# A change to a kernel

A Trainium2 kernel in raw Bass. Each change is traced through the code before it is run; then its result is given, and at the end why.

## The inputs

From the reference program:

~~~python
kernel_name = 'mk_perceiver_d1_seqx_r2_6fbb17'
~~~

The reference program's inputs, by name, type and shape:

~~~text
x: float32 [4, 128, 512]
ctx_1024: float32 [4, 2048, 512]
L0_xattn_w_proj: float32 [512, 512]
L0_xattn_b_proj: float32 [512]
L0_attn_norm_w: float32 [512]
L0_attn_W_in: float32 [512, 192]
L0_attn_b_in: float32 [192]
L0_attn_W_x: float32 [64, 64]
L0_attn_b_x: float32 [64]
L0_attn_W_dt: float32 [64, 64]
L0_attn_b_dt: float32 [64]
L0_attn_W_out: float32 [64, 512]
L0_attn_b_out: float32 [512]
L0_ffn_gate_w: float32 [8, 512]
L0_ffn_gate_bias: float32 [8]
L0_ffn_w1: float32 [8, 512, 512]
L0_ffn_w3: float32 [8, 512, 512]
L0_ffn_w2: float32 [8, 512, 512]
L0_ffn_sw1: float32 [1024, 512]
L0_ffn_sw3: float32 [1024, 512]
L0_ffn_sw2: float32 [512, 1024]
~~~

## The kernel

This version passes the check below. Parts that the changes do not touch are left out, as marked.

~~~python
import concourse.bass as bass
from concourse import mybir
import numpy as np
F32 = mybir.dt.float32
I32 = mybir.dt.int32
F16 = mybir.dt.float16
U32 = mybir.dt.uint32
ALU = mybir.AluOpType
ACT = mybir.ActivationFunctionType
AX = mybir.AxisListType
P = 128
B = 4
D = 512
C = D // P
S = 2048
J = S // P
HD = 32
HG = P // HD
G = B * C
T = B * P
ST = 64
E = 8
K_TOP = 2
HS = J // 2
MB = HG * HG
KS = 3 * HD
KM = KS + 2
SC = float(HD) ** -0.5
EPS = 1e-5
WS = 16.0
NB = K_TOP * T // P + E - 1
NV = NB - E
STAGES = ([("shared", 0, it) for it in range(C)] + [("shared", 1, 0)] + [("block", k, 0) for k in range(NB)]
          + [("shared", 1, it) for it in range(1, C)])
FRONT = C + 1
STAGE_OF = {(kind, a, it): n for n, (kind, a, it) in enumerate(STAGES)}
def stage_of_block(k):
    return STAGE_OF["block", k, 0]
def seq_of_block(k):
    return 1 if k == 0 else k + 2
def seq_of_stage(n):
    kind, a, _ = STAGES[n]
    return seq_of_block(a) if kind == "block" else 2 * a
def home_of(q):
    return {0: 0, 1: 1, 2: 2}.get(q, (q - 1) % 2)
def splits_at(n):
    kind, k, it = STAGES[n]
    if kind == "shared":
        return {0: [(1, 0), (1, 1)], 1: [(1, 2), (2, 0)], 2: [(2, 2), (2, 1)], 3: [(3, 0)],
                4: [(3, 1), (3, 2)]}.get(n, [])
    return ([(seq_of_block(k + 1), m) for m in (1, 2) if 0 < k < NB - 1]
            + [(seq_of_block(k + 2), 0) for _ in range(1) if k + 2 < NB])
def build_program(nc, t, out):
    sb = nc.alloc_sbuf_tensor
    scoped = []
    def temp(name, shape, dt):
        h = nc.sbuf_tensor(name, shape, dt)
        scoped.append(h)
        return h.__enter__()
    x = sb("x_tok", [P, B, D], F32)
    xn = sb("xn", [P, B, D], F32)
    big = sb("ao_wproj", [P, 2 * B, D], F32)
    ao = big[:, 0:B, :].rearrange("p b (c n) -> p (b c) n", c=C)
    wproj = big[:, B:2 * B, :]
    yg = big
    xr = wproj.bitcast(F16)
    win = sb("win", [P, C, 4 * ST], F32)
    normw = sb("normw", [P, C], F32)
    biases = sb("biases", [P, 2, D], F32)
    bproj, bout, zero = biases[:, 0, :], biases[:, 1, :], biases[:, 0, :]
    wx = sb("wx", [P, 2 * ST], F32)
    wout = sb("wout", [P, D], F32)
    cols = sb("cols", [P, 4], F32)
    eps = sb("eps", [P, 2], F32)
    gwt = sb("gwt", [P, C, E], F32)
    gbias = sb("gbias", [P, B, E], F32)
    iota = sb("iota", [P, E], F32)
    starts = sb("slot_starts", [P, E], F32)
    upper = sb("upper", [P, P], F32)
    one = sb("one", [P, P], F32)
    trih = sb("trih", [P, 2, P], F16)
    idf = sb("idf", [P, P], F32)
    idh = sb("idh", [P, P], F16)
    wst = sb("wst", [P, 2, 3, C, D], F32)
    mv = sb("mv", [P, B, 2], F32)
    st6 = sb("st6", [P, B, 6], F32)
    lnv = sb("lnv", [P, 4, B], F32)
    gwh = sb("gwh", [P, C, 2 * E], F16)
    lgs = sb("lgs", [P, 6, B, E], F32)
    top = sb("top", [P, B, 8], F32)
    topi = sb("topi", [P, B, 8], U32)
    topf = sb("topf", [P, B, 8], F32)
    r1 = sb("r1", [P, 3, B], F32)
    oneh = sb("oneh", [P, K_TOP, B, E], F32)
    selh = sb("selh", [P, B, E], F16)
    rk = sb("rk", [P, 4, B, E], F32)
    ex = sb("ex", [P, 6, E], F32)
    exb = sb("exb", [P, NV, E], F32)
    exo = sb("exo", [P, NV], F32)
    exi = sb("exi", [P, NV], I32)
    posf = sb("posf", [P, K_TOP, B], F32)
    posu = sb("posu", [P, K_TOP, B], U32)
    gk = sb("gk", [P, K_TOP, B], F32)
    kt = temp("kt", [P, 2, HG, S // 4], F32)
    kh = temp("kh", [P, 2, HG, S // 4], F16)
    kl = temp("kl", [P, 2, HG, S // 4], F16)
    kstk = temp("kstk", [KM, 2, HG, S], F16)
    v = temp("v", [P, 2, J, P], F32)
    pt = temp("pt", [P, 4, 2, HG, P], F32)
    ps2 = temp("ps2", [P, 4, HG, P], F32)
    xs = temp("xs", [P, 2, HG, KM], F16)
    q1 = temp("q1", [KS, 2, HG, P], F16)
    q2 = temp("q2", [KM, 2, HG, P], F16)
    mx = temp("mx", [P, HG, HG], F32)
    negm = temp("negm", [P, HG, 2], F32)
    rden = temp("rden", [P, P], F32)
    ones = temp("ones", [P, HD], F32)
    for h in reversed(scoped):
        h.__exit__(None, None, None)
    scoped.clear()
    ws = temp("ws", [P, 3, 2, 3, C, D], F16)
    xh = temp("xh", [P, C, T], F16)
    xl = temp("xl", [P, C, T], F16)
    xt = temp("xt", [P, 2, 2 * C, P], F16)
    hf = temp("hf", [P, 2, T], F32)
    hh = temp("hh", [P, 2, T], F16)
    hl = temp("hl", [P, 2, T], F16)
    x1 = temp("x1", [P, B, D], F32)
    x2 = temp("x2", [P, B, D], F32)
    for h in reversed(scoped):
        h.__exit__(None, None, None)
    scoped.clear()
    temp("first_slot", [P, 2 * 3 * C * D], F16)
    hn = temp("scan_hn", [P, B, D], F32)
    hnT = temp("scan_hnT", [P, C, T], F32)
    uz = temp("scan_uz", [P, T], F32)
    sg = temp("scan_sg", [P, T], F32)
    ut = temp("scan_ut", [P, T], F32)
    dt_ = temp("scan_dt", [P, T], F32)
    aa = temp("scan_a", [P, T], F32)
    bb = temp("scan_b", [P, T], F32)
    hsn = temp("scan_h", [P, T], F32)
    yst = temp("scan_y", [P, T], F16)
    wo = temp("scan_wo", [P, 2, D], F16)
    for h in reversed(scoped):
        h.__exit__(None, None, None)
    scoped.clear()
    xs_rows = nc.dram_tensor("xs_rows", (NB * P, 2 * D), F16, kind="Internal").ap()
    ys_rows = nc.dram_tensor("ys_rows", (NB * P, D), F32, kind="Internal").ap()
    xg, ye = x[:, 0:3, :].bitcast(F16), xn[:, 0:2, :]
    sil = win[:, :, :].rearrange("p (h c) n -> p h (c n)", h=2)
    bank = nc.alloc_psum_tensor("bank", [P, 8, 512], F32)
    def half_bank(n):
        return bank[:, n, :].bitcast(F16)
    sem = nc.alloc_semaphore
    consts = sem("consts_loaded")
# ... lines 157 to 226 left out
    xs_zero = sem("slot_rows_zeroed")
    xs_in = sem("tokens_scattered")
    xr_hi = sem("token_rows_high")
    xr_lo = sem("token_rows_low")
# ... lines 231 to 234 left out
    y_st = [sem("block_out_stored_0"), sem("block_out_stored_1")]
    yg_in = [sem(f"expert_rows_gathered_{b}") for b in range(B)]
    eps_set = sem("eps_set")
    wo_hi = sem("w_out_high")
    wo_lo = sem("w_out_low")
    w_hi = [sem(f"w{m}_hi") for m in range(3)]
    w_lo = [sem(f"w{m}_lo") for m in range(3)]
    a_ready = sem("up_gate_ready")
    b_ready = sem("up_value_ready")
    sil_done = sem("silu_done")
    mul_done = sem("mul_done")
    h_hi = sem("h_hi")
    h_lo = sem("h_lo")
    down_done = sem("down_done")
    y_ready = sem("mixture_ready")
    x3_done = sem("x3_done")
    stored = sem("stored")
    MAXIMA = (range(4, 8), range(8, 13), range(13, MB), range(0, 4))
    def block_of(k):
        h, k = divmod(k, 2 * HG)
        return k // 2, 2 * h + k % 2
    def queries_of(j):
        q = xn[:, :, :].rearrange("p b (c n) -> p (b c) n", c=C)[:, j, :].rearrange("p (a d) -> p a d", a=HG)
        return q, xs[:, j % 2, :, :]
    def maxima_in(i, p):
        j = i + 1 + p // 3
        return [(j, k) for k in MAXIMA[p] if j < G]
    def scores_in(i, p):
        return [n for n in (HS * i + 2 * p + 2, HS * i + 2 * p + 3) if n < HS * G]
    CONSTS = [(wproj[:, :, :], "wproj"), (win[:, :, :], "win"), (normw[:, :], "normw"), (bproj[:, :], "bproj"),
              (bout[:, :], "bout"), (wx[:, :], "wx"), (wout[:, :], "wout"), (cols[:, :], "cols"),
              (gwt[:, :, :], "gwt"), (gbias[:, :, :], "gbias"), (iota[:, :], "iota"), (idf[:, :], "idf")]
    block = nc.Block()
    blk = block.__enter__()
    @blk.sync
    def _(sp):
        def load_k(j):
            if j >= 2:
                sp.wait_ge(split_lo, j - 1)
            sp.dma_start(kt[:, j % 2, :, :], t["keysT"][j]).then_inc(kt_in[j % 2], 16)
        def load_v(j):
            if j >= 2:
                sp.wait_ge(pv_done, HS * (j - 1))
            sp.dma_start(v[:, j % 2, :, :], t["vals"][j]).then_inc(v_in[j % 2], 16)
        def copies(j, h, src, rows):
            for row in rows:
                for q in (2 * h, 2 * h + 1):
                    sp.dma_start(kstk[row:row + HD, j % 2, :, q * S // 4:(q + 1) * S // 4],
                                 src[q * HD:(q + 1) * HD, j % 2, :, :]).then_inc(k_rep[j % 2][h], 16)
        def stack(j, h):
            sp.wait_ge(split_lo, j + 1)
            if j >= 2:
                sp.wait_ge(st_done, HS * (j - 2) + HS // 2 * (h + 1))
            copies(j, h, kh, (0, 2 * HD))
            copies(j, h, kl, (HD,))
        sp.dma_start(x[:, 0, :], t["x"][:, 0, :]).then_inc(x0_in, 16)
        load_k(0)
        sp.dma_start(idh[:, :], t["idh"]).then_inc(id_in, 16)
        sp.dma_start(kstk[KS:KM, :, :, :], t["ones"]).then_inc(id_in, 16)
        sp.dma_start(x[:, 1:B, :], t["x"][:, 1:B, :]).then_inc(x_in, 16)
        load_k(1)
        sp.wait_ge(split_hi, 2)
        copies(0, 0, kh, (0, 2 * HD))
        sp.wait_ge(lo_dve, 1)
        sp.wait_ge(split_lo, 1)
        copies(0, 0, kl, (HD,))
        stack(0, 1)
        stack(1, 0)
        load_k(2)
        load_v(0)
        stack(1, 1)
        load_k(3)
        for i in range(G):
            if i + 4 < G:
                load_k(i + 4)
            if i + 1 < G:
                load_v(i + 1)
            if i + 2 < G:
                stack(i + 2, 0)
                stack(i + 2, 1)
            if i == G - 3:
                for dst, name in CONSTS:
                    sp.dma_start(dst, t[name]).then_inc(consts, 16)
            if i == G - 2:
                for u in range(2):
                    for m in range(3):
                        sp.dma_start(wst[:, u, m, :, :], t["ffw"][2 * u, m]).then_inc(w_in[u][m], 16)
        sp.wait_ge(zero_set, 1)
        for k in range(NB):
            sp.dma_start(xs_rows[k * P:(k + 1) * P, :], zero[:, :].bitcast(F16)).then_inc(xs_zero, 16)
        def load_w(q, m, expert):
            sp.wait_ge(w_lo[m], q - 1)
            sp.dma_start(wst[:, q % 2, m, :, :], t["ffw"][expert, m]).then_inc(w_in[q % 2][m], 16)
        for m in range(3):
            load_w(2, m, 1)
        for m in range(3):
            load_w(3, m, 3)
        for k, m in ((2, 0), (2, 2), (2, 1), (3, 0), (3, 1), (3, 2), (4, 0)):
            load_w(seq_of_block(k), m, 2 + k)
        sp.wait_ge(ove_ready, 1)
        over = [sp.value_load(exi[0:1, j:j + 1], min_val=0, max_val=E - 1) for j in range(NV)]
        def expert_of(k):
            return 2 + k if k < E else over[k - E] + 2
        for k in range(4, NB):
            load_w(seq_of_block(k), 1, expert_of(k))
            load_w(seq_of_block(k), 2, expert_of(k))
            if k + 1 < NB:
                load_w(seq_of_block(k + 1), 0, expert_of(k + 1))
        for b in range(B):
            sp.wait_ge(x3_done, b + 1)
            sp.dma_start(out[b], x1[:, b, :]).then_inc(stored, 16)
        sp.wait_ge(stored, 16 * B)
    NC = 16 * len(CONSTS)
    @blk.scalar
    def _(act):
        def split_keys(j, h):
            heads = slice(h * HG // 2, (h + 1) * HG // 2)
            if h == 0:
                act.wait_ge(kt_in[j % 2], 16 * (j // 2 + 1))
                if j >= 2:
                    for half in range(2):
                        act.wait_ge(k_rep[j % 2][half], 16 * 6 * (j // 2))
            act.activation(kh[:, j % 2, heads, :].rearrange("p a s -> p (a s)"),
                           kt[:, j % 2, heads, :].rearrange("p a s -> p (a s)"), ACT.Copy).then_inc(split_hi, 1)
        def root(ready, count, b0, b1):
            act.wait_ge(ready, count)
            act.activation(lnv[:, 0, b0:b1], mv[:, b0:b1, 1], ACT.Sqrt, bias=eps[:, 0:1]).then_inc(roots, 1)
        def take_queries(j):
            act.wait_ge(qT_ready, j + 1)
            if j >= 2:
                act.wait_ge(m_ready, MB * (j - 1))
            act.activation(q1[:, j % 2, :, :], half_bank(6 + (j + 1) % 2)[0:KS, 512:1024]
                           .rearrange("k (a t) -> k a t", a=HG), ACT.Copy).then_inc(q1_done, 1)
        def take_shifted(j):
            act.wait_ge(sh_ready, j + 1)
            if j >= 2:
                act.wait_ge(st_done, HS * (j - 1))
            act.activation(q2[:, j % 2, :, :], half_bank(6 + j % 2)[0:KM, 512:1024]
                           .rearrange("k (a t) -> k a t", a=HG), ACT.Copy).then_inc(q2_done, 1)
        def queries_high(j):
            q, z = queries_of(j)
            act.wait_ge(xn_done, j // C + 1)
            if j >= 2:
                act.wait_ge(sh_ready, j - 1)
            act.activation(z[:, :, 0:2 * HD].rearrange("p a (r d) -> p a r d", r=2),
                           q.unsqueeze(2).broadcast_to([P, HG, 2, HD]), ACT.Copy).then_inc(xs_hi, 1)
        def exponent(n):
            act.wait_ge(st_done, n + 1)
            if n >= 4:
                act.wait_ge(pv_done, n - 3)
                act.wait_ge(add_done, n - 3)
            act.activation(pt[:, n % 4, :, :, :].rearrange("p j a t -> p (j a t)"),
                           bank[:, 2 * (n % 2):2 * (n % 2) + 2, :].rearrange("p j n -> p (j n)"),
                           ACT.Exp, scale=SC).then_inc(exp_done, 1)
        for h in range(2):
            split_keys(0, h)
        act.wait_ge(eps_set, 2)
        root(ln1_var, 1, 0, 1)
        queries_high(0)
        queries_high(1)
        for h in range(2):
            split_keys(1, h)
        root(ln1_var, B, 1, B)
        take_queries(0)
        take_queries(1)
        for h in range(2):
            split_keys(2, h)
        take_shifted(0)
        exponent(0)
        exponent(1)
        queries_high(2)
        for i in range(G):
            for p in range(HS // 2):
                for n in scores_in(i, p):
                    exponent(n)
                if p == 1 and i + 2 < G:
                    take_queries(i + 2)
                if p < 2 and i + 3 < G:
                    split_keys(i + 3, p)
                if p == 2 and i + 1 < G:
                    take_shifted(i + 1)
                if p == 3 and i + 3 < G:
                    queries_high(i + 3)
        def split_first(m):
            act.wait_ge(w_in[0][m], 16)
            act.activation(ws[:, 0, 0, m, :, :].rearrange("p c n -> p (c n)"),
                           wst[:, 0, m, :, :].rearrange("p c n -> p (c n)"), ACT.Copy, scale=WS).then_inc(w_hi[m], 1)
        def split_high(q, m):
            act.wait_ge(w_in[q % 2][m], 16 * (q // 2 + 1))
            if q >= 3:
                before = C - 1 if q == 3 else stage_of_block(q - 4)
                act.wait_ge((a_ready, b_ready, down_done)[m], before + 1)
            act.activation(ws[:, home_of(q), 0, m, :, :].rearrange("p c n -> p (c n)"),
                           wst[:, q % 2, m, :, :].rearrange("p c n -> p (c n)"), ACT.Copy, scale=WS)\
                .then_inc(w_hi[m], 1)
        def copy_high(b):
            act.wait_ge(h3T_ready, b + 1)
            act.activation(xh[:, :, b * P:(b + 1) * P], bank[:, b, :].rearrange("p (c n) -> p c n", c=C),
                           ACT.Copy).then_inc(xh_done, 1)
        def copy_normed(b):
            act.wait_ge(hnT_ready, b + 1)
            act.activation(hnT[:, :, b * P:(b + 1) * P], bank[:, 4 + b, :].rearrange("p (c n) -> p c n", c=C),
                           ACT.Copy).then_inc(hnT_act, 1)
# ... lines 438 to 446 left out
        act.wait_ge(consts, NC)
        act.activation(wo[:, 0, :], wout[:, :], ACT.Copy, scale=WS).then_inc(wo_hi, 1)
        copy_normed(B - 1)
        split_first(1)
# ... lines 451 to 468 left out
        def silu(n):
            act.wait_ge(a_ready, n + 1)
            if n >= 2:
                act.wait_ge(mul_done, n - 1)
            act.activation(sil[:, n % 2, :], bank[:, 6 if n == 1 else 4, :], ACT.Silu, scale=1.0 / WS)\
                .then_inc(sil_done, 1)
        def hidden_high(n):
            act.wait_ge(mul_done, n + 1)
            if n >= 2:
                act.wait_ge(down_done, n - 1)
            act.activation(hh[:, n % 2, :], hf[:, n % 2, :], ACT.Copy).then_inc(h_hi, 1)
        def copy_out(k):
            act.wait_ge(down_done, stage_of_block(k) + 1)
            if k >= 2:
                act.wait_ge(y_st[k % 2], 16 * (k // 2))
            act.activation(ye[:, k % 2, :], bank[:, 7, :], ACT.Copy, scale=1.0 / WS).then_inc(ye_done, 1)
        for n, (kind, k, it) in enumerate(STAGES):
            todo = splits_at(n)
            silu(n)
            for q, m in todo[:1]:
                split_high(q, m)
            hidden_high(n)
            if n > 0 and STAGES[n - 1][0] == "block":
                copy_out(STAGES[n - 1][1])
            for q, m in todo[1:]:
                split_high(q, m)
    @blk.gpsimd
    def _(pool):
        def split_keys(j, a):
            if a % 2 == 0:
                pool.wait_ge(split_hi, 2 * j + a // 2 + 1)
            low = pool.tensor_tensor(kl[:, j % 2, a, :], kt[:, j % 2, a, :], kh[:, j % 2, a, :], ALU.subtract)
            if a == HG - 1:
                low.then_inc(split_lo, 1)
# ... lines 503 to 507 left out
        def queries_low(j):
            q, z = queries_of(j)
            pool.wait_ge(xs_hi, j + 1)
            pool.tensor_tensor(z[:, :, 2 * HD:KS], q, z[:, :, 0:HD], ALU.subtract).then_inc(xs_lo, 1)
# ... lines 512 to 519 left out
        def pair_sum(n):
            pool.wait_ge(exp_done, n + 1)
            if n >= 4:
                pool.wait_ge(den_done, n - 3)
            pool.tensor_tensor(ps2[:, n % 4, :, :], pt[:, n % 4, 0, :, :], pt[:, n % 4, 1, :, :], ALU.add)\
                .then_inc(add_done, 1)
        def add_bias():
            pool.wait_ge(xn_done, B)
            pool.wait_ge(consts, NC)
            for b in range(B):
                pool.tensor_tensor(x[:, b, :], x[:, b, :], bproj[:, :], ALU.add).then_inc(xb_done, 1)
        for i in range(G):
            for hs in range(HS):
# ... lines 533 to 541 left out
        for b in range(B):
            pool.wait_ge(x1_done, b + 1)
            pool.tensor_tensor(x2[:, b, :], x1[:, b, :], bout[:, :], ALU.add).then_inc(x1b_done, 1)
        for b in range(B):
            pool.wait_ge(h_done, b + 1)
            pool.wait_ge(x1b_done, b + 1)
            pool.tensor_tensor(x2[:, b, :], x2[:, b, :], xn[:, b, :], ALU.add).then_inc(x2p_done, 1)
        for b in range(B):
            pool.wait_ge(xr_hi, b + 1)
            pool.tensor_tensor(xr[:, b, D:2 * D], xn[:, b, :], xr[:, b, 0:D], ALU.subtract).then_inc(xr_lo, 1)
        def load_x(k):
            if k >= 3:
                pool.wait_ge(xt_ready, k - 2)
            pool.dma_start(xg[:, k % 3, :], xs_rows[k * P:(k + 1) * P, :]).then_inc(xg_in[k % 3], 16)
        def store_y(k):
            pool.wait_ge(ye_done, k + 1)
            pool.dma_start(ys_rows[k * P:(k + 1) * P, :], ye[:, k % 2, :]).then_inc(y_st[k % 2], 16)
        pool.wait_ge(pos_ready, 1)
        pool.wait_ge(xs_zero, 16 * NB)
        pool.wait_ge(xr_lo, B)
        for b in range(B):
            for k in range(K_TOP):
                pool.indirect_dma_start(xs_rows, bass.IndirectOffsetOnAxis(posu[:, k, b:b + 1], 0), xr[:, b, :], None)\
                    .then_inc(xs_in, 16)
        pool.wait_ge(xs_in, 16 * K_TOP * B)
        for k in range(3):
            load_x(k)
        for k in range(NB):
            if k + 3 < NB:
                load_x(k + 3)
            if k > 0:
                store_y(k - 1)
        store_y(NB - 1)
        for k in range(2):
            pool.wait_ge(y_st[k], 16 * ((NB + 1 - k) // 2))
        for b in range(B):
            for k in range(K_TOP):
                pool.indirect_dma_start(yg[:, K_TOP * b + k, :], None, ys_rows,
                                        bass.IndirectOffsetOnAxis(posu[:, k, b:b + 1], 0)).then_inc(yg_in[b], 16)
    @blk.vector
    def _(dve):
        links = [0]
        def link(ins):
            links[0] += 1
            ins.then_inc(chain, 1)
            dve.wait_ge(chain, links[0])
        def stats(src, b, done):
            link(dve.bn_stats(st6[:, b, :], src[:, b, :]))
            dve.bn_aggr(mv[:, b, :], st6[:, b, :]).then_inc(done, 1)
        def take_max(j, k):
            a, q = block_of(k)
            dve.wait_ge(m_ready, MB * j + k + 1)
            dve.tensor_reduce(mx[:, a, q:q + 1], bank[:, 4 + k % 2, :], AX.X, ALU.max).then_inc(m_taken, 1)
        def shift(j):
            dve.wait_ge(m_taken, MB * (j + 1))
            z = xs[:, j % 2, :, :]
            dve.tensor_reduce(z[:, :, KS:KS + 1], mx[:, :, :], AX.X, ALU.max, negate=True).then_inc(mx_step, 1)
            dve.tensor_reduce(negm[:, :, 0:1], mx[:, :, :], AX.X, ALU.max, negate=True).then_inc(mx_step, 1)
            dve.wait_ge(mx_step, 4 * j + 1)
            dve.tensor_reduce(negm[:, :, 1:2], z[:, :, KS:KS + 1], AX.X, ALU.max, negate=True).then_inc(mx_step, 1)
            dve.wait_ge(mx_step, 4 * j + 3)
            with nc.allow_low_precision(reason="the sum of two terms is exact and rounded once"):
                dve.tensor_reduce(z[:, :, KS + 1:KM], negm[:, :, :], AX.X, ALU.add).then_inc(mx_step, 1)
        def invert(i):
            dve.wait_ge(den_done, HS * (i + 1))
            if i > 0:
                dve.wait_ge(o_free, i)
            dve.reciprocal(rden[:, :], bank[:, 6 + i % 2, P:2 * P]).then_inc(o_rd, 1)
        def divide(i):
            dve.wait_ge(o_rd, i + 1)
            dve.tensor_tensor(ao[:, i, :], bank[:, 6 + i % 2, 0:P], rden[:, :], ALU.mult).then_inc(o_free, 1)
        def first_norm(b0, b1):
            for b in range(b0, b1):
                stats(x, b, ln1_var)
        def first_normed(b0, b1):
            link(dve.reciprocal(lnv[:, 2, b0:b1], lnv[:, 0, b0:b1]))
            for b in range(b0, b1):
                dve.tensor_scalar(xn[:, b, :], x[:, b, :], mv[:, b, 0:1], lnv[:, 2, b:b + 1], ALU.subtract,
                                  ALU.mult).then_inc(xn_done, 1)
        dve.wait_ge(x0_in, 16)
        first_norm(0, 1)
# ... lines 623 to 637 left out
        def scale_win():
            dve.wait_ge(consts, NC)
            for c in range(C):
                dve.tensor_scalar(win[:, c, :], win[:, c, :], normw[:, c:c + 1], None, ALU.mult)\
                    .then_inc(win_done, 1)
        for i in range(G):
# ... lines 644 to 655 left out
        def split_low(q, m):
            dve.wait_ge(w_hi[m], q + 1)
            dve.scalar_tensor_tensor(ws[:, home_of(q), 1, m, :, :].rearrange("p c n -> p (c n)"),
                                     wst[:, q % 2, m, :, :].rearrange("p c n -> p (c n)"), WS,
                                     ws[:, home_of(q), 0, m, :, :].rearrange("p c n -> p (c n)"),
                                     ALU.mult, ALU.subtract).then_inc(w_lo[m], 1)
        dve.wait_ge(xb_done, B)
        for b in range(B):
            dve.wait_ge(proj_done, b + 1)
            dve.tensor_tensor(x1[:, b, :], bank[:, b, :], x[:, b, :], ALU.add).then_inc(x1_done, 1)
            dve.wait_ge(x1_done, b + 1)
            stats(x1, b, ln2_var)
            dve.wait_ge(roots, 4 + 2 * b)
            link(dve.reciprocal(lnv[:, 2:4, b:b + 1], lnv[:, 0:2, b:b + 1]))
            dve.tensor_scalar(hn[:, b, :], x1[:, b, :], mv[:, b, 0:1], lnv[:, 3, b:b + 1], ALU.subtract, ALU.mult)\
                .then_inc(hn_done, 1)
            dve.tensor_scalar(xn[:, b, :], x1[:, b, :], mv[:, b, 0:1], lnv[:, 2, b:b + 1], ALU.subtract, ALU.mult)\
                .then_inc(h_done, 1)
        dve.wait_ge(one_set, 2)
        dve.tensor_scalar(starts[:, :], iota[:, :], float(P), None, ALU.mult)
        link(dve.tensor_tensor_scan(upper[:, :], one[:, :], idf[:, :], 0.0, ALU.mult, ALU.add))
        dve.tensor_tensor(trih[:, 0, :], upper[:, :], idf[:, :], ALU.subtract).then_inc(tri_done, 1)
        dve.wait_ge(wo_hi, 1)
        dve.scalar_tensor_tensor(wo[:, 1, :], wout[:, :], WS, wo[:, 0, :], ALU.mult, ALU.subtract).then_inc(wo_lo, 1)
        link(dve.tensor_copy(gwh[:, :, 0:E], gwt[:, :, :]))
        dve.tensor_tensor(gwh[:, :, E:2 * E], gwt[:, :, :], gwh[:, :, 0:E], ALU.subtract).then_inc(gw_split, 1)
        split_low(0, 0)
        split_low(0, 1)
        dve.wait_ge(dt_done, 1)
        link(dve.tensor_scalar(aa[:, :], dt_[:, :], -1.0, 1.0, ALU.mult, ALU.add))
        dve.wait_ge(ut_done, 1)
        link(dve.tensor_tensor(bb[:, :], dt_[:, :], ut[:, :], ALU.mult))
        for b in range(B):
            part = slice(b * P, (b + 1) * P)
            scan = dve.tensor_tensor_scan(hsn[:, part], aa[:, part], bb[:, part], 0.0, ALU.mult, ALU.add)
        link(scan)
        dve.wait_ge(sg_done, 1)
        for n in range(2):
            part = slice(n * T // 2, (n + 1) * T // 2)
            dve.tensor_tensor(yst[:, part], hsn[:, part], sg[:, part], ALU.mult)
            link(dve.tensor_tensor(aa[:, part], hsn[:, part], sg[:, part], ALU.mult))
            dve.tensor_tensor(yst[ST:2 * ST, part], aa[ST:2 * ST, part], yst[ST:2 * ST, part], ALU.subtract)\
                .then_inc(y_done, 1)
        def third_norm(b):
            dve.wait_ge(roots, 11 + b)
            link(dve.reciprocal(lnv[:, 2, b:b + 1], lnv[:, 0, b:b + 1]))
            dve.tensor_scalar(xn[:, b, :], x2[:, b, :], mv[:, b, 0:1], lnv[:, 2, b:b + 1], ALU.subtract,
                              ALU.mult).then_inc(h3_done, 1)
        def split_tokens(b):
            dve.wait_ge(xh_done, b + 1)
            dve.tensor_tensor(xl[:, :, b * P:(b + 1) * P], bank[:, b, :].rearrange("p (c n) -> p c n", c=C),
                              xh[:, :, b * P:(b + 1) * P], ALU.subtract).then_inc(xl_done, 1)
        for b in range(B):
            dve.wait_ge(scan_out, b + 1)
            dve.wait_ge(x2p_done, b + 1)
            dve.scalar_tensor_tensor(x2[:, b, :], bank[:, 4 + b, :], 1.0 / WS, x2[:, b, :], ALU.mult, ALU.add)\
                .then_inc(x2_done, 1)
            dve.wait_ge(x2_done, b + 1)
            stats(x2, b, ln3_var)
            if b > 0:
                third_norm(b - 1)
            if b > 1:
                split_tokens(b - 2)
        third_norm(B - 1)
        split_tokens(B - 2)
        split_tokens(B - 1)
        split_low(0, 2)
        dve.wait_ge(log_ready, 1)
        lg = bank[:, 0, 0:B * E].rearrange("p (b e) -> p b e", b=B)
        def over_e(col):
            return r1[:, col, :].unsqueeze(2).broadcast_to([P, B, E])
        link(dve.tensor_reduce(r1[:, 0, :], lg, AX.X, ALU.max))
        dve.tensor_tensor(lgs[:, 0, :, :], lg, over_e(0), ALU.subtract).then_inc(log_sub, 1)
        def choose_experts():
            dve.wait_ge(log_exp, 1)
            link(dve.tensor_reduce(r1[:, 1, :], lgs[:, 1, :, :], AX.X, ALU.add))
            link(dve.reciprocal(r1[:, 2, :], r1[:, 1, :]))
            link(dve.tensor_tensor(lgs[:, 2, :, :], lgs[:, 1, :, :], over_e(2), ALU.mult))
            link(dve.tensor_tensor(lgs[:, 3, :, :], lgs[:, 2, :, :], gbias[:, :, :], ALU.add))
            for b in range(B):
                link(dve.max(top[:, b, :], lgs[:, 3, b, :]))
                link(dve.max_index(topi[:, b, :], top[:, b, :], lgs[:, 3, b, :]))
            link(dve.tensor_copy(topf[:, :, :], topi[:, :, :]))
            for k in range(K_TOP):
                last = dve.tensor_tensor(oneh[:, k, :, :], iota[:, :].unsqueeze(1).broadcast_to([P, B, E]),
                                         topf[:, :, k:k + 1].broadcast_to([P, B, E]), ALU.is_equal)
            link(last)
            dve.tensor_tensor(selh[:, :, :], oneh[:, 0, :, :], oneh[:, 1, :, :], ALU.add).then_inc(sel_done, 1)
        def place_tokens():
            ranks = bank[:, 1, 0:B * E].rearrange("p (b e) -> p b e", b=B)
            total = bank[:, 1, B * E:(B + 1) * E]
            limits, order = starts[:, 1:4], iota[:, 0:NV]
            def per_token(row):
                return row.unsqueeze(1).broadcast_to([P, B, E])
            dve.wait_ge(rank_ready, 1)
            link(dve.tensor_tensor(ex[:, 0:3, :], total.unsqueeze(1).broadcast_to([P, 3, E]),
                                   limits.unsqueeze(2).broadcast_to([P, 3, E]), ALU.is_gt))
            link(dve.tensor_reduce(ex[:, 3, :], ex[:, 0:3, :].rearrange("p j e -> p e j"), AX.X, ALU.add))
            dve.tensor_scalar(rk[:, 1, :, :], ranks, float(P), None, ALU.is_ge)
            link(dve.tensor_tensor_scan(ex[:, 4, :], one[:, 0:E], ex[:, 3, :], 0.0, ALU.mult, ALU.add))
            link(dve.tensor_tensor(ex[:, 5, :], ex[:, 4, :], ex[:, 3, :], ALU.subtract))
            link(dve.tensor_scalar(ex[:, 5, :], ex[:, 5, :], float(P), float((E - 1) * P), ALU.mult, ALU.add))
            link(dve.tensor_tensor(ex[:, 5, :], ex[:, 5, :], starts[:, :], ALU.subtract))
            dve.tensor_tensor(rk[:, 0, :, :], ranks, per_token(starts[:, :]), ALU.add)
            link(dve.tensor_tensor(rk[:, 1, :, :], rk[:, 1, :, :], per_token(ex[:, 5, :]), ALU.mult))
            link(dve.tensor_tensor(rk[:, 0, :, :], rk[:, 0, :, :], rk[:, 1, :, :], ALU.add))
            for k in range(K_TOP):
                last = dve.tensor_tensor(rk[:, 2 + k, :, :], rk[:, 0, :, :], oneh[:, k, :, :], ALU.mult)
            link(last)
            link(dve.tensor_reduce(posf[:, :, :], rk[:, 2:4, :, :], AX.X, ALU.add))
            dve.tensor_copy(posu[:, :, :], posf[:, :, :]).then_inc(pos_ready, 1)
            link(dve.tensor_tensor(exb[:, :, :], ex[:, 4, :].unsqueeze(1).broadcast_to([P, NV, E]),
                                   order.unsqueeze(2).broadcast_to([P, NV, E]), ALU.is_le))
            link(dve.tensor_reduce(exo[:, :], exb[:, :, :], AX.X, ALU.add))
            dve.tensor_scalar(exi[:, :], exo[:, :], float(E - 1), None, ALU.min).then_inc(ove_ready, 1)
            for k in range(K_TOP):
                last = dve.tensor_tensor(rk[:, k, :, :], lgs[:, 2, :, :], oneh[:, k, :, :], ALU.mult)
            link(last)
            link(dve.tensor_reduce(gk[:, :, :], rk[:, 0:2, :, :], AX.X, ALU.add))
        def gated(n):
            dve.wait_ge(sil_done, n + 1)
            dve.wait_ge(b_ready, n + 1)
            dve.scalar_tensor_tensor(hf[:, n % 2, :], bank[:, 7 if n == 1 else 5, :], 1.0 / WS, sil[:, n % 2, :],
                                     ALU.mult, ALU.mult).then_inc(mul_done, 1)
        def hidden_low(n):
            dve.wait_ge(h_hi, n + 1)
            dve.tensor_tensor(hl[:, n % 2, :], hf[:, n % 2, :], hh[:, n % 2, :], ALU.subtract).then_inc(h_lo, 1)
        def slots(k):
            dve.wait_ge(xt_ready, k + 1)
            if k >= 2:
                dve.wait_ge(b_ready, stage_of_block(k - 2) + 1)
            dve.tensor_copy(xt[:, k % 2, :, :], half_bank(6).rearrange("p (c n) -> p c n", c=2 * C)).then_inc(xt_done, 1)
        choose_experts()
        for n, (kind, k, it) in enumerate(STAGES):
            todo = splits_at(n)
            gated(n)
            if n == 0:
                place_tokens()
            for q, m in todo[:1]:
                split_low(q, m)
            hidden_low(n)
            if n == FRONT - 1:
                slots(0)
                slots(1)
            if kind == "block" and k + 2 < NB:
                slots(k + 2)
            for q, m in todo[1:]:
                split_low(q, m)
        for b in range(B):
            dve.wait_ge(yg_in[b], 16 * K_TOP)
            link(dve.scalar_tensor_tensor(x2[:, b, :], yg[:, K_TOP * b, :], gk[:, 0, b:b + 1], x2[:, b, :], ALU.mult,
                                          ALU.add))
            link(dve.scalar_tensor_tensor(x2[:, b, :], yg[:, K_TOP * b + 1, :], gk[:, 1, b:b + 1], x2[:, b, :],
                                          ALU.mult, ALU.add))
        for b in range(B):
            dve.wait_ge(y_ready, b + 1)
            dve.scalar_tensor_tensor(x1[:, b, :], bank[:, b, :], 1.0 / WS, x2[:, b, :], ALU.mult, ALU.add)\
                .then_inc(x3_done, 1)
    @blk.tensor
    def _(pe):
        def queries(j):
            pe.wait_ge(xs_lo, j + 1)
            if j >= 3:
                pe.wait_ge(o_free, j - 2)
            for a in range(HG):
                mm = pe.transpose(half_bank(6 + (j + 1) % 2)[0:KS, 512 + a * P:512 + (a + 1) * P],
                                  xs[:, j % 2, a, 0:KS], idh[:, :])
            mm.then_inc(qT_ready, 1)
        def max_scores(j, k):
            a, q = block_of(k)
            if k == 0:
                pe.wait_ge(q1_done, j + 1)
            if k % (2 * HG) == 0:
                pe.wait_ge(k_rep[j % 2][k // (2 * HG)], 16 * 6 * (j // 2 + 1))
            if j > 0 or k >= 2:
                pe.wait_ge(m_taken, MB * j + k - 1)
            pe.matmul(bank[:, 4 + k % 2, :], q1[:, j % 2, a, :], kstk[0:KS, j % 2, a, q * 512:(q + 1) * 512],
                      start=True, stop=True).then_inc(m_ready, 1)
        def shifted(j):
            pe.wait_ge(mx_step, 4 * j + 4)
            pe.wait_ge(q1_done, min(j + 2, G))
            for a in range(HG):
                mm = pe.transpose(half_bank(6 + j % 2)[0:KM, 512 + a * P:512 + (a + 1) * P], xs[:, j % 2, a, :],
                                  idh[:, :])
            mm.then_inc(sh_ready, 1)
        def scores(n):
            i, hs = divmod(n, HS)
            if hs == 0:
                pe.wait_ge(q2_done, i + 1)
            if n >= 2:
                pe.wait_ge(exp_done, n - 1)
            for j in range(2):
                tile = 2 * hs + j
                for a in range(HG):
                    mm = pe.matmul(bank[:, 2 * (n % 2) + j, a * P:(a + 1) * P],
                                   kstk[:, i % 2, a, tile * P:(tile + 1) * P], q2[:, i % 2, a, :],
                                   start=True, stop=True)
            mm.then_inc(st_done, 1)
        def values(n):
            i, hs = divmod(n, HS)
            pe.wait_ge(exp_done, n + 1)
            if hs == 0:
                pe.wait_ge(v_in[i % 2], 16 * (i // 2 + 1))
                if i >= 2:
                    pe.wait_ge(o_free, i - 1)
            for j in range(2):
                tile = 2 * hs + j
                for a in range(HG):
                    mm = pe.matmul(bank[a * HD:(a + 1) * HD, 6 + i % 2, 0:P], v[:, i % 2, tile, a * HD:(a + 1) * HD],
                                   pt[:, n % 4, j, a, :], start=(tile == 0), stop=(tile == J - 1),
                                   skip_group_check=True)
            mm.then_inc(pv_done, 1)
        def denominators(n):
            i, hs = divmod(n, HS)
            pe.wait_ge(add_done, n + 1)
            for a in range(HG):
                mm = pe.matmul(bank[a * HD:(a + 1) * HD, 6 + i % 2, P:2 * P], ones[:, :], ps2[:, n % 4, a, :],
                               start=False, stop=(hs == HS - 1), skip_group_check=True)
            mm.then_inc(den_done, 1)
        pe.wait_ge(ones_set, 1)
        pe.wait_ge(id_in, 32)
        queries(0)
        queries(1)
        for k in range(MB):
            max_scores(0, k)
        shifted(0)
        def first_products(i, p):
            tenants = maxima_in(i, p)
            for j, k in tenants[0:2]:
                max_scores(j, k)
            for a, n in enumerate(scores_in(i, p)):
                scores(n)
                if p == 1 and a == 0 and i + 2 < G:
                    queries(i + 2)
                for j, k in tenants[2 + a:3 + a]:
                    max_scores(j, k)
            for j, k in tenants[4:]:
                max_scores(j, k)
        def second_products(i, p):
            done = [HS * i + 2 * p, HS * i + 2 * p + 1]
            for n in (done[0] - 2, done[1] - 2):
                if n >= 0:
                    denominators(n)
            for n in done:
                values(n)
        first_products(-1, 3)
        for i in range(G):
            for p in range(3):
                first_products(i, p)
                second_products(i, p)
            if i + 1 < G:
                shifted(i + 1)
            tenants = maxima_in(i, 3)
# ... lines 909 to 919 left out
        def project(b):
            pe.wait_ge(o_free, C * (b + 1))
            for c in range(C):
                mm = pe.matmul(bank[:, b, :], ao[:, C * b + c, :], wproj[:, c, :], start=(c == 0), stop=(c == C - 1))
            mm.then_inc(proj_done, 1)
        def transpose_normed(b):
            pe.wait_ge(hn_done, b + 1)
            for c in range(C):
                mm = pe.transpose(bank[:, 4 + b, c * P:(c + 1) * P], hn[:, b, c * P:(c + 1) * P], idf[:, :])
            mm.then_inc(hnT_ready, 1)
        def scan_in(b0, b1, n, columns, ready):
            pe.wait_ge(hnT_act, b1)
            part = slice(b0 * P, b1 * P)
            for c in range(C):
                mm = pe.matmul(bank[:, n, part], win[:, c, columns], hnT[:, c, part], start=(c == 0),
                               stop=(c == C - 1))
            mm.then_inc(ready, 1)
        UZ, GG = slice(0, 2 * ST), slice(2 * ST, 4 * ST)
# ... lines 938 to 958 left out
        for b in range(B):
# ... lines 960 to 962 left out
            mm.then_inc(scan_out, 1)
        def up(n, it, tokens=slice(0, T), last=True):
            part = slice(it * P, (it + 1) * P)
            home = home_of(seq_of_stage(n))
            for m in range(2):
# ... lines 968 to 976 left out
        def up_block(n, k):
            home = home_of(seq_of_stage(n))
            pe.wait_ge(xt_done, k + 1)
            for m in range(2):
                pe.wait_ge(w_lo[m], seq_of_stage(n) + 1)
                for it in range(C):
                    part = slice(it * P, (it + 1) * P)
                    o = bank[:, 4 + m, part]
                    for c in range(C):
# ... lines 986 to 990 left out
        def transpose_slots(k):
            pe.wait_ge(xg_in[k % 3], 16 * (k // 3 + 1))
            pe.wait_ge(xt_done, k) if k else pe.wait_ge(mul_done, 2)
            for c in range(2 * C):
                mm = pe.transpose(half_bank(6)[:, c * P:(c + 1) * P], xg[:, k % 3, c * P:(c + 1) * P], idh[:, :])
            mm.then_inc(xt_ready, 1)
        def transpose_tokens(b):
            pe.wait_ge(h3_done, b + 1)
            for c in range(C):
                mm = pe.transpose(bank[:, b, c * P:(c + 1) * P], xn[:, b, c * P:(c + 1) * P], idf[:, :])
            mm.then_inc(h3T_ready, 1)
        FIRST, SECOND = slice(0, T // 2), slice(T // 2, T)
# ... lines 1003 to 1035 left out
        def down(n):
            kind, k, it = STAGES[n]
            home = home_of(seq_of_stage(n))
            pe.wait_ge(w_lo[2], seq_of_stage(n) + 1)
            pe.wait_ge(h_lo, n + 1)
            if kind == "shared":
                for b in range(B):
                    part = slice(b * P, (b + 1) * P)
                    pe.matmul(bank[:, b, :], hh[:, n % 2, part], ws[:, home, 0, 2, it, :], start=(n == 0), stop=False,
                              skip_group_check=True)
                    pe.matmul(bank[:, b, :], hh[:, n % 2, part], ws[:, home, 1, 2, it, :], start=False, stop=False,
                              skip_group_check=True)
                    mm = pe.matmul(bank[:, b, :], hl[:, n % 2, part], ws[:, home, 0, 2, it, :], start=False,
                                   stop=(n == len(STAGES) - 1), skip_group_check=True)
                    if n == len(STAGES) - 1:
                        mm.then_inc(y_ready, 1)
                if n < len(STAGES) - 1:
                    mm.then_inc(down_done, 1)
                return
            pe.wait_ge(ye_done, k) if k else pe.wait_ge(mul_done, 2)
            for it in range(C):
                part = slice(it * P, (it + 1) * P)
                pe.matmul(bank[:, 7, :], hh[:, n % 2, part], ws[:, home, 0, 2, it, :], start=(it == 0), stop=False)
                pe.matmul(bank[:, 7, :], hh[:, n % 2, part], ws[:, home, 1, 2, it, :], start=False, stop=False)
                mm = pe.matmul(bank[:, 7, :], hl[:, n % 2, part], ws[:, home, 0, 2, it, :], start=False,
                               stop=(it == C - 1))
            mm.then_inc(down_done, 1)
        ranks()
        for n, (kind, k, it) in enumerate(STAGES):
            if n < 2:
                continue
            pe.wait_ge(mul_done, n if n > 2 else 1)
            if kind == "shared":
                up(n, it)
            else:
                up_block(n, k)
            if n == 2:
                pe.wait_ge(pos_ready, 1)
                down(0)
            if n == FRONT - 1:
                transpose_slots(0)
            down(n - 1)
            if n == FRONT - 1:
                transpose_slots(1)
            if kind == "block" and k + 2 < NB:
                transpose_slots(k + 2)
        down(len(STAGES) - 1)
    block.__exit__(None, None, None)
def kernel(**inputs):
    import concourse.bacc as bacc
# ... lines 1086 to 1088 left out
    def rows(w):
        w = w.reshape(*w.shape[:-2], w.shape[-2] // P, P, w.shape[-1])
        return np.moveaxis(w, -2, -3)
    def spread(row):
        return np.broadcast_to(row, (P, *row.shape))
    w1 = np.concatenate([a["ffn_sw1"].reshape(2, D, D), a["ffn_w1"]])
    w3 = np.concatenate([a["ffn_sw3"].reshape(2, D, D), a["ffn_w3"]])
# ... lines 1096 to 1125 left out
    for name, arr in arrays.items():
        arr = np.ascontiguousarray(arr)
        feed[f"in_{name}"] = arr
        aps[name] = nc.dram_tensor(f"in_{name}", arr.shape, mybir.dt.from_np(arr.dtype), kind="ExternalInput").ap()
    out = nc.dram_tensor("out_0", (B, P, D), F32, kind="ExternalOutput").ap()
    build_program(nc, aps, out)
    r = run_bass_kernel_spmd(nc, [feed], core_ids=[0])
    return r.results[0]["out_0"]
~~~

## The check

Each version is built for the chip and then run in the instruction-level simulator with its race detector on. The run must end, and the outputs must be finite and agree with the reference within bounds. A version can fail by a data race, a semaphore race, a deadlock, NaN or inf, wrong values, a read of memory that it has not written, or a refusal by the build. The simulator fills memory that was never written with NaN and refuses most reads of bytes that still belong to an earlier tile. The race detector takes semaphore waits and drains, with what follows from them, as order. Queue order serves between TensorE's matmuls and transposes, except in the row-tile case below; on another engine it does not order a compute instruction's write after an earlier compute instruction's read, whatever the distance. It also counts as data races, when nothing orders them, two engines on one PSUM bank and 32-partition quadrant, reads included; two matmuls from different row tiles of one tiling mode into one bank and quadrant; and two Pool instructions in which different Q7 cores both read or both write the same 16 partitions, the cores being counted from each operand's start partition. A wait on an engine's compute instruction covers its earlier compute instructions. Most reads of SBUF or PSUM bytes last written under another tensor's name are refused, padding included.

## Change 1, to the kernel above

~~~diff
--- before.py
+++ after.py
@@ -30,9 +30,9 @@
 WS = 16.0
 NB = K_TOP * T // P + E - 1
 NV = NB - E
-STAGES = ([("shared", 0, it) for it in range(C)] + [("shared", 1, 0)] + [("block", k, 0) for k in range(NB)]
-          + [("shared", 1, it) for it in range(1, C)])
-FRONT = C + 1
+STAGES = ([("shared", 0, it) for it in range(C)] + [("block", k, 0) for k in range(NB)]
+          + [("shared", 1, it) for it in range(C)])
+FRONT = C
 STAGE_OF = {(kind, a, it): n for n, (kind, a, it) in enumerate(STAGES)}
 def stage_of_block(k):
     return STAGE_OF["block", k, 0]
@@ -46,9 +46,8 @@
 def splits_at(n):
     kind, k, it = STAGES[n]
     if kind == "shared":
-        return {0: [(1, 0), (1, 1)], 1: [(1, 2), (2, 0)], 2: [(2, 2), (2, 1)], 3: [(3, 0)],
-                4: [(3, 1), (3, 2)]}.get(n, [])
-    return ([(seq_of_block(k + 1), m) for m in (1, 2) if 0 < k < NB - 1]
+        return {1: [(1, 0)], 2: [(1, 1), (2, 0)], 3: [(2, 1), (1, 2), (2, 2), (3, 0)]}.get(n, [])
+    return ([(seq_of_block(k + 1), m) for m in (1, 2) if k < NB - 1]
             + [(seq_of_block(k + 2), 0) for _ in range(1) if k + 2 < NB])
 def build_program(nc, t, out):
     sb = nc.alloc_sbuf_tensor
@@ -327,6 +326,7 @@
             sp.dma_start(wst[:, q % 2, m, :, :], t["ffw"][expert, m]).then_inc(w_in[q % 2][m], 16)
         for m in range(3):
             load_w(2, m, 1)
+        sp.wait_ge(xs_in, 16 * K_TOP * B)
         for m in range(3):
             load_w(3, m, 3)
         for k, m in ((2, 0), (2, 2), (2, 1), (3, 0), (3, 1), (3, 2), (4, 0)):
@@ -786,14 +786,30 @@
                 dve.wait_ge(b_ready, stage_of_block(k - 2) + 1)
             dve.tensor_copy(xt[:, k % 2, :, :], half_bank(6).rearrange("p (c n) -> p c n", c=2 * C)).then_inc(xt_done, 1)
         choose_experts()
+        def combine(b):
+            dve.wait_ge(yg_in[b], 16 * K_TOP)
+            link(dve.scalar_tensor_tensor(x2[:, b, :], yg[:, K_TOP * b, :], gk[:, 0, b:b + 1], x2[:, b, :], ALU.mult,
+                                          ALU.add))
+            link(dve.scalar_tensor_tensor(x2[:, b, :], yg[:, K_TOP * b + 1, :], gk[:, 1, b:b + 1], x2[:, b, :],
+                                          ALU.mult, ALU.add))
+        def finish(b):
+            dve.wait_ge(y_ready, b + 1)
+            dve.scalar_tensor_tensor(x1[:, b, :], bank[:, b, :], 1.0 / WS, x2[:, b, :], ALU.mult, ALU.add)\
+                .then_inc(x3_done, 1)
         for n, (kind, k, it) in enumerate(STAGES):
             todo = splits_at(n)
+            if n == len(STAGES) - 1:
+                for b in range(B):
+                    combine(b)
             gated(n)
+            if n < 2:
+                hidden_low(n)
             if n == 0:
                 place_tokens()
             for q, m in todo[:1]:
                 split_low(q, m)
-            hidden_low(n)
+            if n >= 2:
+                hidden_low(n)
             if n == FRONT - 1:
                 slots(0)
                 slots(1)
@@ -802,15 +818,7 @@
             for q, m in todo[1:]:
                 split_low(q, m)
         for b in range(B):
-            dve.wait_ge(yg_in[b], 16 * K_TOP)
-            link(dve.scalar_tensor_tensor(x2[:, b, :], yg[:, K_TOP * b, :], gk[:, 0, b:b + 1], x2[:, b, :], ALU.mult,
-                                          ALU.add))
-            link(dve.scalar_tensor_tensor(x2[:, b, :], yg[:, K_TOP * b + 1, :], gk[:, 1, b:b + 1], x2[:, b, :],
-                                          ALU.mult, ALU.add))
-        for b in range(B):
-            dve.wait_ge(y_ready, b + 1)
-            dve.scalar_tensor_tensor(x1[:, b, :], bank[:, b, :], 1.0 / WS, x2[:, b, :], ALU.mult, ALU.add)\
-                .then_inc(x3_done, 1)
+            finish(b)
     @blk.tensor
     def _(pe):
         def queries(j):
~~~

### Trace

1. The hunks, in order.
 - `STAGES`: `("shared", 1, 0)` moves behind the blocks, where the other three already are; `FRONT` becomes 4. With NB=15: stages 0-3 shared 0, 4-18 blocks 0-14, 19-22 shared 1.
 - `splits_at`: new (q, m) lists, block 0 now included; touches `ws`, `wst`, `w_hi`, `w_lo`.
 - SP: an added `sp.wait_ge(xs_in, 128)` before `load_w(3, m, 3)`.
 - DVE: `combine(b)` goes before `gated(22)`, and `finish(b)` stays after the loop; touches `x2`, `yg`, `gk`, `x1`, banks 0-3.
 - DVE: `hidden_low(0)` and `hidden_low(1)` move ahead of `place_tokens` and the first split; touches `hf`, `hl`, `h_lo`.

2. Per-m order of splits. `split_low` uses `dve.wait_ge(w_hi[m], q + 1)`, which shows the high half of q done if each m sees q rising without gaps.
 - Stage 1 gives (1,0). Stage 2 gives (1,1),(2,0). Stage 3 gives (2,1),(1,2),(2,2),(3,0).
 - Block 0 (stage 4) gives (3,1),(3,2),(4,0); block 1 gives (4,1),(4,2),(5,0). Block 12 gives (15,1),(15,2),(16,0), block 13 gives (16,1),(16,2), block 14 none.
 - m=0: 0,1,2,3,...,16. m=1 and m=2 likewise, with q=0 before the loop. Each q appears once, and ACT and DVE walk the same list in the same order.

3. Are weights ready in time? Block 0 has sequence 1, home 1. `up_block` at stage 4 waits `w_lo[m]>=2`: m=0 from stage 1, m=1 from stage 2. `down(4)` runs in iteration 5 and waits `w_lo[2]>=2`, from stage 3. Block 1 (stage 5, sequence 3) needs `w_lo[0]>=4` from stage 3 and `w_lo[1]>=4` from stage 4. Shared 1 needs 3, long met at stage 19. No consumer precedes its producer.

4. Is a live home overwritten? Homes: q=0→0, 1→1, 2→2, 3→0, 4→1, 5→0.
 - q=3 uses `before = C - 1` = 3, so it waits `a_ready`, `b_ready` or `down_done` >= 4, the last shared-0 stage. That is still stage 3.
 - q=4 uses `stage_of_block(0)` = 4, wait 5. q=16 uses `stage_of_block(12)` = 16, wait 17, for home 1, which block 12 (q=14, home 1) used.
 - Home 2 is written once and kept until stage 22.
 The low half follows by `w_hi`. Homes 1 and 2 alias scan tensors, but their first writes move later (stage 1 instead of 0, stage 2 instead of 1), so the order that covers them remains.

5. Can ACT stall in a cycle at stage 4? (3,2) waits `down_done>=4`. PE iteration 4 does `up_block(4, 0)`, then `down(3)`, which needs `h_lo>=4` from stage 3 and `w_lo[2]>=1`. At that point DVE may sit in `slots(2)`, waiting `xt_ready>=3`; PE reaches `transpose_slots(2)` after `down(3)`, needing `xt_done>=2` from stage 3. Neither needs (3,2). At stage 5, (4,2) waits `down_done>=5`, supplied by `down(4)` in iteration 5 after `w_lo[1]>=4`. It moves on.

6. SP order. `load_w(3,0..2)` waits `w_lo>=2`, reached at stages 1, 2, 3. Next come (4,0),(4,2),(4,1) at `w_lo>=3`: stages 2, 3, 3. Then (5,0) at `w_lo[0]>=4` needs split (3,0), whose load was already issued. (5,1),(5,2),(6,0) need stage 4. The k=4 trip loads (6,1),(6,2) after (4,1),(4,2) of stage 5 and (7,0) after (5,0), while split (6,1) comes at stage 7. No load waits on a split that needs a later load.

7. Does the added `xs_in` wait close a loop? The eight scatters add 16 each, so 128 is the full total; the Trainium skill's DMA page says only the full increment shows that data landed. The scatters need `pos_ready`, `xs_zero` and `xr_lo`. `xs_zero` DMAs are issued by SP earlier; q=0,1,2 are loaded before the wait. `pos_ready` comes from DVE stage 0, which asks for no q=3 weight. `ranks` is partly left out, but it precedes PE's loop in the printed order and does not change. The wait ends.

8. `FRONT - 1` = 3: PE does `up(3)`, `transpose_slots(0)`, `down(2)`, `transpose_slots(1)`. The first waits `mul_done>=2`, which means stage 1's reads of banks 6 and 7 are over (`gated(1)` follows `sil_done`). `slots(0)` at DVE stage 3 feeds `xt_done>=1` for the second. `down(2)` needs `h_lo>=3`, from stage 2. DVE reads bank 6 only between `xt_ready` and `xt_done`, so no bank conflict appears.

9. `hf` write after read on DVE, where queue order gives nothing. `gated(2)` rewrites `hf[:, 0, :]` read by `hidden_low(0)`. PE's `up(2)` precedes `down(0)`, so PE does not order this pair. `hidden_low(0)` now precedes `place_tokens`, whose `link` calls wait on later DVE instructions; by the check's rule such a wait covers earlier ones. For `gated(3)` against `hidden_low(1)`: `down(1)` waits `h_lo>=2` in iteration 2, before `up(3)`, and `gated(3)` waits `b_ready>=4`. Later n repeat that through `down(n-2)`. Ordered throughout.

10. Can `hidden_low(0)` block place tokens? It waits `h_hi>=1`; ACT stage 0 is `silu(0)`, `hidden_high(0)` with no split between, needing only `mul_done>=1`. At stage 1 ACT does split (1,0), whose load was issued in the attention phase, then `hidden_high(1)`. Free of cycles.

11. Block output. `copy_out(k)` runs at the stage after each block, stages 5-19; copy_out(14) lies at stage 19 after `down(18)`. PE's `down` for block k waits `ye_done>=k`, given in time by the previous stage's copy, which the next iteration's split lists do not obstruct.

12. `combine` at DVE stage 22 waits `yg_in[b]>=32`, two gathers. They follow `store_y(14)` and `ye_done>=15`, produced at stage 19. PE iteration 22 meanwhile needs `mul_done>=22` for `up`, and ACT only `a_ready`; neither is needed by the gathers in reverse. `gk` was closed by a `link` in `place_tokens`; both writes to `x2` are linked, so `finish` reads settled bytes. `finish` waits `y_ready>=b+1`, and PE then goes on to another bank.

13. Accumulation: `down` in banks 0-3 starts with `start=(n == 0)`; blocks use banks 4-7, so the bits survive to stages 19-22. The PSUM page confines a clearing to one bank and its quadrants. Sums stay right; `stop` and `y_ready` fall at stage 22.

14. Weighing. No fault was found in the printed lines; the unseen parts of `kernel`, `ranks` and `up_block` keep some doubt. The riskiest access is the `hf` reuse at `gated(2)`, closed by the `link` waits in `place_tokens`; next is the early home-0 rewrite by (3,0), closed by `a_ready>=4`. The forecast is a pass.

Verdict before the run: it passes the check (chance of passing: 86 in 100).

### Result

The version passed the check. It also gave the right result on a Trainium2 chip.

## Why change 1 passed

A near version failed with a data race:

~~~text
RaceCondition: Single-core race (core 0)
WRITE(wst) without proper synchronization with prior op READ(wst) which is DVE instruction #494, but this WRITE is only synchronized with DVE instructions through #493. The current op is SDMA packets on HWDGE queue of SP (qSPDynamicHW) engines 0,1,2,3,4,5,6,7,8,9,10,11,12,13,14,15 (#266 on engine 0).
[cut]
~~~

From that version to this one:

~~~diff
--- before.py
+++ after.py
@@ -47,5 +47,5 @@
     kind, k, it = STAGES[n]
     if kind == "shared":
-        return {1: [(1, 0)], 2: [(1, 1), (2, 0)], 3: [(2, 1), (2, 2), (1, 2), (3, 0)]}.get(n, [])
+        return {1: [(1, 0)], 2: [(1, 1), (2, 0)], 3: [(2, 1), (1, 2), (2, 2), (3, 0)]}.get(n, [])
     return ([(seq_of_block(k + 1), m) for m in (1, 2) if k < NB - 1]
             + [(seq_of_block(k + 2), 0) for _ in range(1) if k + 2 < NB])
~~~

The easiest place to break was the staging buffer `wst`, where two slots are recycled by a count. `sp.wait_ge(w_lo[m], q - 1)` guards each reload. For `load_w(3, 2, 3)` it asks `w_lo[2]` for 2, taken to mean that `split_low(0, 2)` and `split_low(1, 2)` are done, so slot 1 is free. The count names no slot; only the list order makes that true. The line that keeps it right is `3: [(2, 1), (1, 2), (2, 2), (3, 0)]`.

The near version put `(2, 2)` before `(1, 2)`. There `split_low(2, 2)` reads slot 0 yet raises `w_lo[2]` to 2. The load then may overwrite `wst[:, 1, 2]` while `split_low(1, 2)` is still to read it. The message fits: a DMA on SP's queue writes `wst`, ordered only through DVE #493, against the read by #494. Likely #493 is `split_low(2, 2)` and #494 `split_low(1, 2)`; the message names neither.

The deciding rule comes from the code: a counted wait frees slot `q % 2` only if splits of each m run in rising q. The message shows the result. `down(4)` also waits for 2, but its wait for `h_lo>=5` is met by `hidden_low(4)`, which DVE runs after both splits, so it would still have followed `split_low(1, 2)`.

The trace in hindsight. The forecast was right. Step 2 decided it: the list for m=2 recounts as 0, 1, 2, 3, ..., 16, each once, and step 6 has `w_lo[2]` reach 2 at stage 3, which by step 2's list is (1,2). Step 2 looked at rising q for `w_hi` only, and step 6 asked about stalls; the reuse of a `wst` slot was never put as a question, and step 14 named the `hf` reuse instead. Step 12's "ACT only `a_ready`" is not exact: `silu(22)` also waits `mul_done>=21`, which `gated(20)` gives before `combine`. Steps 3, 7 and 8 leaned on `up_block` and `up`, partly left out, and on `ranks`, of which only the call is printed; the pass, in simulator and on chip, settles those doubts for this version.

To carry over. When a change reorders steps that free rotating buffer slots by a shared counter, check that the step which brings the counter to each awaited value is the one that read the slot about to be overwritten, or a later compute step of the same engine.
